# Rebalancing the first layer's attention schedule: score and key projection order on the tensor engine, and where the probability half-sums run

A Trainium2 kernel in raw Bass, reviewed for correctness before it was run.

## The reference

~~~python
import numpy as np
import jax
import jax.numpy as jnp
def _softmax(x, axis=-1):
    return jax.nn.softmax(x, axis=axis)
def _gelu(x):
    return jax.nn.gelu(x, approximate=True)
def _silu(x):
    return jax.nn.silu(x)
def _sigmoid(x):
    return jax.nn.sigmoid(x)
def _layernorm(x, axis=-1, eps=1e-05):
    m = jnp.mean(x, axis=axis, keepdims=True)
    v = jnp.var(x, axis=axis, keepdims=True)
    return (x - m) / jnp.sqrt(v + eps)
def _scatter_add(tgt, idx, src, axis=0):
    return tgt.at[idx].add(src)
def _segment_sum(src, seg, n):
    return jax.ops.segment_sum(src, seg, n)
kernel_name = 'mk_flamingo_gated_d2_seqx_r8_d456e7'
def setup_inputs(seed: int=0):
    np.random.seed(seed)
    _w = jnp.asarray
    def _rec_inputs():
        import jax
        import jax.numpy as jnp
        _rk = jax.random.key(seed)
        x = 7.22e-05 + 1 * jax.random.normal(jax.random.fold_in(_rk, 1), (16, 64, 512), jnp.float32)
        _lenS = 64 - jax.random.randint(jax.random.fold_in(_rk, 7), (16,), 0, max(1, 64 // 4) + 1, jnp.int32)
        _lenS2 = 64 - jax.random.randint(jax.random.fold_in(_rk, 8), (16,), 0, max(1, 64 // 4) + 1, jnp.int32)
        _ctx_4096P = jax.random.normal(jax.random.fold_in(_rk, 11), (16, 16, 512), jnp.float32)
        _ctx_4096c = jax.random.dirichlet(jax.random.fold_in(_rk, 511), 0.3 * jnp.ones((16,), jnp.float32), (16, 64))
        _ctx_4096t = jnp.einsum('bsk,bkd->bsd', _ctx_4096c, _ctx_4096P)
        _ctx_4096t = _ctx_4096t * jax.lax.rsqrt(jnp.mean(jnp.square(_ctx_4096t)) + 1e-12) * 0.953939
        ctx_4096 = 4.13588e-05 + 0.999923 * (_ctx_4096t + 0.3 * jax.random.normal(jax.random.fold_in(_rk, 611), (16, 64, 512), jnp.float32))
        _g = jax.random.normal(jax.random.fold_in(_rk, 9001), (2, 2), jnp.float32)
        _g = jnp.sign(_g) * jnp.maximum(jnp.abs(_g), 1.0) + (_g == 0) * 1.0
        g_xattn = _g[0]
        g_ffn = _g[1]
        return (x, ctx_4096, g_xattn, g_ffn)
    x, ctx_4096, g_xattn, g_ffn = _rec_inputs()
    def _L0_xattn_setup():
        import jax, jax.numpy as jnp
        import numpy as np
        B, C, T = (4, 64, 512)
        DQK = 64
        key = jax.random.key(seed)
        ks = jax.random.split(key, 8)
        s = 1.0 / np.sqrt(C)
        return {'x': jax.random.normal(ks[0], (B, C, T), dtype=jnp.float32), 'init': jax.random.normal(ks[1], (B, C, T), dtype=jnp.float32), 'Wq': jax.random.normal(ks[2], (DQK, C), dtype=jnp.float32) * s, 'bq': jax.random.normal(ks[3], (DQK,), dtype=jnp.float32) * s, 'Wk': jax.random.normal(ks[4], (DQK, C), dtype=jnp.float32) * s, 'bk': jax.random.normal(ks[5], (DQK,), dtype=jnp.float32) * s, 'Wv': jax.random.normal(ks[6], (C, C), dtype=jnp.float32) * s, 'bv': jax.random.normal(ks[7], (C,), dtype=jnp.float32) * s}
    _L0_xattn_all = _L0_xattn_setup()
    _L0_xattn_in = {k: v for k, v in _L0_xattn_all.items() if k in ('Wq', 'bq', 'Wk', 'bk', 'Wv', 'bv')}
    del _L0_xattn_all
    def _L0_ffn_setup():
        import jax, jax.numpy as jnp
        import numpy as np
        B, T, D_IN, D_OUT = (8, 256, 512, 512)
        N_LORAS, RANK = (16, 32)
        SCALING = 1.0
        key = jax.random.key(seed)
        ks = jax.random.split(key, 8)
        std = 1.0 / D_IN ** 0.5
        x = jax.random.normal(ks[0], (B, T, D_IN), dtype=jnp.float32)
        idx = jax.random.randint(ks[1], (B,), 0, N_LORAS)
        gate = jax.nn.one_hot(idx, N_LORAS, dtype=jnp.float32)
        kernel = jax.random.normal(ks[2], (D_IN, D_OUT), dtype=jnp.float32) * std
        bias = jnp.zeros((D_OUT,), dtype=jnp.float32)
        lora_A = jax.random.normal(ks[3], (N_LORAS, RANK, D_IN), dtype=jnp.float32) * std
        lora_B = jax.random.normal(ks[4], (N_LORAS, D_OUT, RANK), dtype=jnp.float32) * 0.01
        lora_A_shared = jax.random.normal(ks[5], (RANK, D_IN), dtype=jnp.float32) * std
        lora_B_shared = jax.random.normal(ks[6], (D_OUT, RANK), dtype=jnp.float32) * 0.01
        return {'x': x, 'gate': gate, 'kernel': kernel, 'bias': bias, 'lora_A': lora_A, 'lora_B': lora_B, 'lora_A_shared': lora_A_shared, 'lora_B_shared': lora_B_shared}
    _L0_ffn_all = _L0_ffn_setup()
    _L0_ffn_in = {k: v for k, v in _L0_ffn_all.items() if k in ('gate', 'kernel', 'bias', 'lora_A', 'lora_B', 'lora_A_shared', 'lora_B_shared')}
    del _L0_ffn_all
    def _L1_xattn_setup():
        import jax, jax.numpy as jnp
        import numpy as np
        NUM_HEADS = 8
        def _proj(W, b, x):
            return jnp.einsum('oi,bil->bol', W, x) + b[:, None]
        key = jax.random.key(seed)
        ks = jax.random.split(key, 11)
        B, D, L = (16, 64, 512)
        s = 1.0 / np.sqrt(D).astype(np.float32)
        return {'x_query': jax.random.normal(ks[0], (B, D, L), jnp.float32), 'x_key': jax.random.normal(ks[1], (B, D, L), jnp.float32), 'x_value': jax.random.normal(ks[2], (B, D, L), jnp.float32), 'Wq': jax.random.normal(ks[3], (D, D), jnp.float32) * s, 'bq': jax.random.normal(ks[4], (D,), jnp.float32) * 0.01, 'Wk': jax.random.normal(ks[5], (D, D), jnp.float32) * s, 'bk': jax.random.normal(ks[6], (D,), jnp.float32) * 0.01, 'Wv': jax.random.normal(ks[7], (D, D), jnp.float32) * s, 'bv': jax.random.normal(ks[8], (D,), jnp.float32) * 0.01, 'Wo': jax.random.normal(ks[9], (D, D), jnp.float32) * s, 'bo': jax.random.normal(ks[10], (D,), jnp.float32) * 0.01}
    _L1_xattn_all = _L1_xattn_setup()
    _L1_xattn_in = {k: v for k, v in _L1_xattn_all.items() if k in ('Wq', 'bq', 'Wk', 'bk', 'Wv', 'bv', 'Wo', 'bo')}
    del _L1_xattn_all
    def _L1_ffn_setup():
        import jax, jax.numpy as jnp
        import numpy as np
        BLOCK_SIZE = 64
        OUT_F, IN_F = (512, 512)
        def dequantize(qweights, scales, block_size=BLOCK_SIZE):
            shape = qweights.shape
            n = qweights.size
            flat = qweights.reshape(-1)
            pad = -n % block_size
            if pad:
                flat = jnp.pad(flat, (0, pad))
            blocks = flat.reshape(-1, block_size).astype(scales.dtype) * scales
            return blocks.reshape(-1)[:n].reshape(shape)
        key = jax.random.key(seed)
        k_x, k_w, k_s, k_b = jax.random.split(key, 4)
        x = jax.random.normal(k_x, (4, 256, 512), dtype=jnp.float32)
        quantized_weights = jax.random.randint(k_w, (OUT_F, IN_F), -128, 128, dtype=jnp.int32).astype(jnp.int8)
        n_blocks = (OUT_F * IN_F + BLOCK_SIZE - 1) // BLOCK_SIZE
        scale_values = jax.random.uniform(k_s, (n_blocks, 1), minval=0.001, maxval=0.02, dtype=jnp.float32)
        bias = jax.random.normal(k_b, (OUT_F,), dtype=jnp.float32) * 0.02
        return {'x': x, 'quantized_weights': quantized_weights, 'scale_values': scale_values, 'bias': bias}
    _L1_ffn_all = _L1_ffn_setup()
    _L1_ffn_in = {k: v for k, v in _L1_ffn_all.items() if k in ('quantized_weights', 'scale_values', 'bias')}
    del _L1_ffn_all
    return {'x': x, 'ctx_4096': ctx_4096, 'g_xattn': g_xattn, 'g_ffn': g_ffn, 'L0_xattn_Wq': _L0_xattn_in['Wq'], 'L0_xattn_bq': _L0_xattn_in['bq'], 'L0_xattn_Wk': _L0_xattn_in['Wk'], 'L0_xattn_bk': _L0_xattn_in['bk'], 'L0_xattn_Wv': _L0_xattn_in['Wv'], 'L0_xattn_bv': _L0_xattn_in['bv'], 'L0_ffn_gate': _L0_ffn_in['gate'], 'L0_ffn_kernel': _L0_ffn_in['kernel'], 'L0_ffn_bias': _L0_ffn_in['bias'], 'L0_ffn_lora_A': _L0_ffn_in['lora_A'], 'L0_ffn_lora_B': _L0_ffn_in['lora_B'], 'L0_ffn_lora_A_shared': _L0_ffn_in['lora_A_shared'], 'L0_ffn_lora_B_shared': _L0_ffn_in['lora_B_shared'], 'L1_xattn_Wq': _L1_xattn_in['Wq'], 'L1_xattn_bq': _L1_xattn_in['bq'], 'L1_xattn_Wk': _L1_xattn_in['Wk'], 'L1_xattn_bk': _L1_xattn_in['bk'], 'L1_xattn_Wv': _L1_xattn_in['Wv'], 'L1_xattn_bv': _L1_xattn_in['bv'], 'L1_xattn_Wo': _L1_xattn_in['Wo'], 'L1_xattn_bo': _L1_xattn_in['bo'], 'L1_ffn_quantized_weights': _L1_ffn_in['quantized_weights'], 'L1_ffn_scale_values': _L1_ffn_in['scale_values'], 'L1_ffn_bias': _L1_ffn_in['bias']}
def reference(x, ctx_4096, g_xattn, g_ffn, L0_xattn_Wq, L0_xattn_bq, L0_xattn_Wk, L0_xattn_bk, L0_xattn_Wv, L0_xattn_bv, L0_ffn_gate, L0_ffn_kernel, L0_ffn_bias, L0_ffn_lora_A, L0_ffn_lora_B, L0_ffn_lora_A_shared, L0_ffn_lora_B_shared, L1_xattn_Wq, L1_xattn_bq, L1_xattn_Wk, L1_xattn_bk, L1_xattn_Wv, L1_xattn_bv, L1_xattn_Wo, L1_xattn_bo, L1_ffn_quantized_weights, L1_ffn_scale_values, L1_ffn_bias):
    import jax
    import jax.numpy as jnp
    def _L0_xattn_ref(x, init, Wq, bq, Wk, bk, Wv, bv):
        import jax, jax.numpy as jnp
        import numpy as np
        B, C, T = (4, 64, 512)
        DQK = 64
        q = jnp.einsum('dc,bct->btd', Wq, init) + bq
        k = jnp.einsum('dc,bct->bdt', Wk, init) + bk[None, :, None]
        R = jnp.einsum('btd,bds->bts', q, k)
        attention = jax.nn.softmax(R, axis=-1)
        v = jnp.einsum('oc,bct->bto', Wv, x) + bv
        out = jnp.einsum('bts,bsc->bct', attention, v)
        return out
    def _L0_ffn_ref(x, gate, kernel, bias, lora_A, lora_B, lora_A_shared, lora_B_shared):
        import jax, jax.numpy as jnp
        import numpy as np
        B, T, D_IN, D_OUT = (8, 256, 512, 512)
        N_LORAS, RANK = (16, 32)
        SCALING = 1.0
        base_out = jnp.matmul(x, kernel) + bias
        b = gate.shape[0]
        x_flat = x.reshape(b, -1, x.shape[-1])
        A_eff = jnp.einsum('bn,nri->bri', gate, lora_A)
        B_eff = jnp.einsum('bn,nor->bor', gate, lora_B)
        Ax = jnp.einsum('bri,bti->btr', A_eff, x_flat)
        delta_flat = jnp.einsum('bor,btr->bto', B_eff, Ax)
        Ax_s = jnp.einsum('ri,bti->btr', lora_A_shared, x_flat)
        delta_flat = delta_flat + jnp.einsum('or,btr->bto', lora_B_shared, Ax_s)
        delta = delta_flat.reshape(x.shape[:-1] + (kernel.shape[-1],))
        return base_out + (SCALING * delta).astype(base_out.dtype)
    def _L1_xattn_ref(x_query, x_key, x_value, Wq, bq, Wk, bk, Wv, bv, Wo, bo):
        import jax, jax.numpy as jnp
        import numpy as np
        NUM_HEADS = 8
        def _proj(W, b, x):
            return jnp.einsum('oi,bil->bol', W, x) + b[:, None]
        B, D, L = x_query.shape
        h = NUM_HEADS
        Lh = L // h
        q = _proj(Wq, bq, x_query)
        k = _proj(Wk, bk, x_key)
        v = _proj(Wv, bv, x_value)
        qh = q.reshape(B, D, h, Lh).transpose(2, 0, 1, 3)
        kh = k.reshape(B, D, h, Lh).transpose(2, 0, 1, 3)
        vh = v.reshape(B, D, h, Lh).transpose(2, 0, 1, 3)
        scale = 1.0 / jnp.sqrt(jnp.asarray(Lh, x_query.dtype))
        scores = jnp.einsum('hbdk,hbek->hbde', qh, kh) * scale
        p = jax.nn.softmax(scores, axis=-1)
        xh = jnp.einsum('hbde,hbek->hbdk', p, vh)
        x = xh.transpose(1, 2, 0, 3).reshape(B, D, L)
        return _proj(Wo, bo, x)
    def _L1_ffn_ref(x, quantized_weights, scale_values, bias):
        import jax, jax.numpy as jnp
        import numpy as np
        BLOCK_SIZE = 64
        OUT_F, IN_F = (512, 512)
        def dequantize(qweights, scales, block_size=BLOCK_SIZE):
            shape = qweights.shape
            n = qweights.size
            flat = qweights.reshape(-1)
            pad = -n % block_size
            if pad:
                flat = jnp.pad(flat, (0, pad))
            blocks = flat.reshape(-1, block_size).astype(scales.dtype) * scales
            return blocks.reshape(-1)[:n].reshape(shape)
        w_fp = dequantize(quantized_weights, scale_values)
        return jnp.einsum('bsi,oi->bso', x, w_fp) + bias
    x = x + jnp.tanh(g_xattn[0]) * _L0_xattn_ref(_layernorm(x, axis=-1), ctx_4096, L0_xattn_Wq, L0_xattn_bq, L0_xattn_Wk, L0_xattn_bk, L0_xattn_Wv, L0_xattn_bv)
    x = x + jnp.tanh(g_ffn[0]) * _L0_ffn_ref(_layernorm(x, axis=-1), L0_ffn_gate, L0_ffn_kernel, L0_ffn_bias, L0_ffn_lora_A, L0_ffn_lora_B, L0_ffn_lora_A_shared, L0_ffn_lora_B_shared)
    x = x + jnp.tanh(g_xattn[1]) * _L1_xattn_ref(_layernorm(x, axis=-1), ctx_4096, ctx_4096, L1_xattn_Wq, L1_xattn_bq, L1_xattn_Wk, L1_xattn_bk, L1_xattn_Wv, L1_xattn_bv, L1_xattn_Wo, L1_xattn_bo)
    x = x + jnp.tanh(g_ffn[1]) * _L1_ffn_ref(_layernorm(x, axis=-1), L1_ffn_quantized_weights, L1_ffn_scale_values, L1_ffn_bias)
    return x
_drawn_inputs = setup_inputs
def setup_inputs(seed=0):
    import zlib
    import numpy as np
    out = dict(_drawn_inputs(seed))
    spreads = {'g_ffn': (-1.0, 0.2), 'L0_ffn_bias': (0.0, 0.1)}
    factors = {'L0_xattn_bk': 64.0,
     'L0_xattn_bv': 8.0,
     'L1_xattn_bq': 35.235,
     'L1_xattn_bk': 32.774,
     'L1_xattn_bv': 61.497,
     'L1_xattn_bo': 64.0,
     'L1_ffn_bias': 60.253}
    for name, (base, spread) in spreads.items():
        noise = np.random.default_rng([zlib.crc32(name.encode()), seed]).standard_normal(out[name].shape)
        drawn = base * np.exp(spread * noise) if base else spread * noise
        out[name] = jnp.asarray(drawn.astype(out[name].dtype))
    for name, factor in factors.items():
        out[name] = (out[name] * factor).astype(out[name].dtype)
    return out
~~~

## The kernel before

This version passed the check below.

Parts that the change does not touch are left out, as marked.

~~~python
from contextlib import ExitStack
import concourse.bass as bass
from concourse import mybir
F32 = mybir.dt.float32
F32R = mybir.dt.float32r
I8 = mybir.dt.int8
I32 = mybir.dt.int32
ALU = mybir.AluOpType
ACT = mybir.ActivationFunctionType
AX = mybir.AxisListType
P = 128
C = 64
T = 512
NB = 16
PAIRS = NB * C // P
KC = T // P
H = 8
E = T // H
NL, R = 16, 32
QB_ = 64
EPS = 1e-5
Q1 = C + 1
def flamingo_two_layers(nc, a, out):
    with ExitStack() as ctx:
        def sb(name, shape, dt=F32):
            return ctx.enter_context(nc.sbuf_tensor(name, shape, dt))
        def ps(name, shape):
            return ctx.enter_context(nc.psum_tensor(name, shape, F32))
        def sem(name):
            return ctx.enter_context(nc.semaphore(name))
# ... lines 31 to 91 left out
        neg_max = sb("neg_max", [P, 2, KC])
        prob = sb("prob", [P, 2, KC, T])
        half = sb("half", [P, 2, T])
        prob_sum = sb("prob_sum", [P, 2, T])
        v0 = sb("v0", [P, KC, P])
# ... lines 97 to 145 left out
        kern_hi_done = sem("kern_hi_done")
        kern_lo_done = sem("kern_lo_done")
        gate_ready = sem("gate_ready")
        gate_done = sem("gate_done")
        mix_done = sem("mix_done")
        ae_ready = sem("ae_ready")
        ae_hi_done = sem("ae_hi_done")
        ae_lo_done = sem("ae_lo_done")
        be_ready = sem("be_ready")
        be_done = sem("be_done")
        sh_ready = sem("sh_ready")
        sh_done = sem("sh_done")
        low_b_done = sem("low_b_done")
        w1_deq_done = sem("w1_deq_done")
        w1_ready = sem("w1_ready")
        w1_hi_done = sem("w1_hi_done")
        w1_lo_done = sem("w1_lo_done")
        b1_done = sem("b1_done")
        waits_passed = sem("waits_passed")
        x_ln_in = sem("x_ln_in")
        x_res_in = sem("x_res_in")
        ctx2_in = sem("ctx2_in")
        ctx1_in = sem("ctx1_in")
        stored = sem("stored")
        bn_done = [sem(f"bn_done{i}") for i in range(4)]
        mv_done = [sem(f"mv_done{i}") for i in range(4)]
        eps_done = [sem(f"eps_done{i}") for i in range(4)]
        rstd_done = [sem(f"rstd_done{i}") for i in range(4)]
        ln_done = [sem(f"ln_done{i}") for i in range(4)]
        ca_done = sem("ca_done")
        cb_hi_done = sem("cb_hi_done")
        cb_lo_done = sem("cb_lo_done")
        qk_ready = sem("qk_ready")
        qa_done = sem("qa_done")
        qb_hi_done = sem("qb_hi_done")
        qb_lo_done = sem("qb_lo_done")
        nat_ready = sem("nat_ready")
        max_done = sem("max_done")
        row_ready = sem("row_ready")
        row_done = sem("row_done")
        tr_ready = sem("tr_ready")
        exp_done = sem("exp_done")
        v0_ready = sem("v0_ready")
        v0_done = sem("v0_done")
        num_ready = sem("num_ready")
        numer_done = sem("numer_done")
        half_done = sem("half_done")
        sum_done = sem("sum_done")
        den_ready = sem("den_ready")
        denom_done = sem("denom_done")
        recip_done = sem("recip_done")
        att_done = sem("att_done")
        x1_done = sem("x1_done")
        k1_ready = sem("k1_ready")
        k1_done = sem("k1_done")
        pn_done = sem("pn_done")
        v1_ready = sem("v1_ready")
        v1_done = sem("v1_done")
        xt_ready = sem("xt_ready")
        xt_hi_done = sem("xt_hi_done")
        xt_lo_done = sem("xt_lo_done")
        low_a_done = sem("low_a_done")
        low_ready = sem("low_ready")
        low_done = sem("low_done")
        f0_ready = sem("f0_ready")
        x2_done = sem("x2_done")
        q1_ready = sem("q1_ready")
        q1_done = sem("q1_done")
        s1_ready = sem("s1_ready")
        hmax_done = sem("hmax_done")
        shift_done = sem("shift_done")
        p1_done = sem("p1_done")
        hsum_done = sem("hsum_done")
        hrec_done = sem("hrec_done")
        pt_ready = sem("pt_ready")
        pt_done = sem("pt_done")
        o1_ready = sem("o1_ready")
        heads_done = sem("heads_done")
        wo_ready = sem("wo_ready")
        x3_done = sem("x3_done")
        x3b_done = sem("x3b_done")
        yt_ready = sem("yt_ready")
        yt_hi_done = sem("yt_hi_done")
        yt_lo_done = sem("yt_lo_done")
        f1_ready = sem("f1_ready")
        gated_done = sem("gated_done")
        x4_done = sem("x4_done")
        N_M, N_GATES, N_V0, N_ATTN1, N_LORA_A, N_LORA_B, N_FFN1 = 5, 2, 4, 14, 3, 3, 3
        x_rows = a["x"].rearrange("b c t -> (b c) t")
        c_rows = a["ctx_4096"].rearrange("b c t -> (b c) t")
        o_rows = out.rearrange("b c t -> (b c) t")
        def rows_of(dram, p):
            return dram[bass.ds(p * P, P), :]
        def whole(ap):
            return ap.rearrange("p a b -> p (a b)")
        def tail_ffn1(p):
            return (scores[1][:, 0, :], scores[0][:, 1, :], scores[0][:, 0, :])[p - PAIRS + 3]
        def ffn0_bank(A):
            return g7 if A else g6
        def low_rank_bank(A):
            return g6 if A else g7
        block = ctx.enter_context(nc.Block())
        def passed(eng):
# ... lines 249 to 260 left out
        def _(sp):
# ... lines 262 to 268 left out
            def before():
# ... lines 270 to 274 left out
                for k in range(2):
                    half = slice(C * k, C * k + C)
                    sp.dma_start(diag[half, V0, half], a["L0_xattn_Wv"]).then_inc(w_v0, 16)
                    sp.dma_start(bv0_col[half, :], a["L0_xattn_bv"].unsqueeze(1)).then_inc(w_v0, 16)
                sp.dma_start(gate_t[:], a["L0_ffn_gate"].rearrange("b n -> n b"), allow_slow_non_contiguous=True).then_inc(w_lora_a, 16)
                sp.dma_start(lora_a[:], a["L0_ffn_lora_A"].rearrange("(c n) r i -> (n r) c i", n=4)).then_inc(w_lora_a, 16)
                sp.dma_start(share_a[:], a["L0_ffn_lora_A_shared"]).then_inc(w_lora_a, 16)
                for n, name in ((WK, "L1_xattn_Wk"), (WV, "L1_xattn_Wv"), (WQ, "L1_xattn_Wq"), (WO, "L1_xattn_Wo")):
                    for k in range(2):
                        half = slice(C * k, C * k + C)
                        sp.dma_start(diag[half, n, half], a[name]).then_inc(w_attn1, 16)
                for dst, name in ((bq1_row, "L1_xattn_bq"), (bk1_row, "L1_xattn_bk")):
                    sp.dma_start(dst[:], a[name].unsqueeze(0).unsqueeze(0).broadcast_to([P, 2, C])).then_inc(w_attn1, 16)
# ... lines 288 to 324 left out
        def _(act):
# ... lines 326 to 361 left out
            def exponentials(t, b, g):
                act.wait_ge(tr_ready, t * 4 + (2 * b + g + 1))
                nc.scalar.activation(prob[:, b, 2 * g:2 * g + 2, :], scores[g][:], ACT.Exp).then_inc(exp_done, 1)
            def step(t, A, B, Cc, D, last=False):
                first = isinstance(t, int) and t == 0
# ... lines 367 to 450 left out
        def _(pe):
# ... lines 452 to 471 left out
            def effective_a(k):
# ... lines 473 to 475 left out
                elif k == 1:
                    pe.wait_ge(diag_done, 5)
                else:
                    pe.wait_ge(ae_lo_done, k - 1)
                for c in range(KC):
# ... lines 481 to 494 left out
            def turn_w1(k):
                pe.wait_ge(w1_deq_done, KC)
                if k < 2:
                    pe.wait_ge(exp_done, 4)
                else:
                    pe.wait_ge(w1_lo_done, k - 1)
                for o in range(KC):
# ... lines 502 to 511 left out
            def make_qk(t):
                pe.wait_ge(cb_lo_done, t + 1)
                pe.wait_ge(ca_done, t + 1)
                if isinstance(t, int) and t == 0:
                    pe.wait_ge(m_done, 3)
                else:
                    pe.wait_ge(numer_done, t)
                    pe.wait_ge(denom_done, t)
                for b in range(2):
                    to = (bank_a, bank_b)[b][0:Q1, :]
                    mm(to, m_hi[:], cb[:, b, :], start=True, stop=False)
                    mm(to, m_lo[:], ca[0:C, b, :], start=False, stop=True).then_inc(qk_ready, 1)
            def natural(t, b, g):
                pe.wait_ge(qa_done, t * 2 + (b + 1))
                if b == 0 and not (isinstance(t, int) and t == 0):
                    if g == 0:
                        pe.wait_ge(k1_done, t)
                        pe.wait_ge(v1_done, t)
                    else:
                        pe.wait_ge(exp_done, t * 4)
                        if isinstance(t, int) and t == 1:
                            pe.wait_ge(w1_lo_done, KC)
# ... lines 534 to 539 left out
            def max_rows(t, b):
                pe.wait_ge(max_done, t * 4 + (2 * b + 2))
                if b == 0:
                    pe.wait_ge(qb_lo_done, t * 2 + 2)
                else:
                    pe.wait_ge(row_done, t * 2 + 1)
                for c in range(KC):
                    last = nc.tensor.transpose(bank_b[0:1, c * P:c * P + P], neg_max[:, b, c:c + 1], ident[:])
                last.then_inc(row_ready, 1)
            def transposed(t, b, g):
# ... lines 550 to 552 left out
                if b == 0:
                    pe.wait_ge(max_done, t * 4 + (g + 3))
                else:
                    pe.wait_ge(exp_done, t * 4 + (g + 1))
                for j in range(2):
                    c = 2 * g + j
# ... lines 559 to 568 left out
            def numerator(t, chunks):
                pe.wait_ge(v0_done, t + 1)
                for c in chunks:
                    if c % 2 == 0:
                        pe.wait_ge(exp_done, t * 4 + (3 + c // 2))
                    for b in range(2):
                        last = mm(bank_a[C * b:C * b + C, :], v0[:, c, C * b:C * b + C], prob[:, b, c, :],
                                  start=(c == 0), stop=(c == KC - 1))
                return last
            def denominator(t):
# ... lines 579 to 582 left out
                last.then_inc(den_ready, 1)
            def make_k1(t):
                pe.wait_ge(ctx1_in, t * 16 + 16)
                pe.wait_ge(exp_done, t * 4 + 3)
                for c in range(KC):
                    last = mm(scores[0][:, 0, c * P:c * P + P], ctx1[:, c * P:c * P + P], diag_t[:, WK, :], start=True, stop=True)
# ... lines 589 to 656 left out
            def project(t, bank):
                pe.wait_ge(heads_done, t - 1)
                mm(bank, diag_t[:, WO, :], heads[:], start=True, stop=True).then_inc(wo_ready, 1)
            def turn_y(t, A, B):
                pe.wait_ge(ln_done[3], t - 1)
                if B and not A:
                    pe.wait_ge(low_done, t)
                for c in range(KC):
                    last = nc.tensor.transpose(g7[:, c * P:c * P + P], norm[3][:, c * P:c * P + P], ident[:])
                last.then_inc(yt_ready, 1)
            def ffn1(p, bank, chunks):
                pe.wait_ge(yt_lo_done, p + 1)
                for c in chunks:
                    for n, (x, w) in enumerate(((yt_hi, w1_hi), (yt_hi, w1_lo), (yt_lo, w1_hi))):
                        last = mm(bank, x[:, c, :], w[:, c, :], start=(c == 0 and n == 0), stop=(c == KC - 1 and n == 2))
                return last
            def step(t, A, B, Cc, D, last=False):
                first = isinstance(t, int) and t == 0
                if A:
                    make_qk(t)
                if D:
                    ffn1(t - 3, g7, range(KC)).then_inc(f1_ready, 1)
                if B and not A:
                    pe.wait_ge(exp_done, 4 * PAIRS)
                    ffn1(PAIRS - 3, tail_ffn1(PAIRS - 3), [0, 1])
                if B:
                    turn_x(t, Cc)
                if Cc and not A:
                    project(t, scores[1][:, 1, :])
                if A:
                    natural(t, 0, 0)
                if A:
                    natural(t, 0, 1)
                if first:
                    gate_and_wv0()
                if B and not A:
                    ffn1(PAIRS - 3, tail_ffn1(PAIRS - 3), [2])
                if A and B:
                    if D:
                        pe.wait_ge(gated_done, t - 2)
                    ffn0_hi(t, ffn0_bank(A))
                if A:
                    natural(t, 1, 0)
                if B:
                    low_rank(t, low_rank_bank(A))
                if A:
                    max_rows(t, 0)
                if Cc and A:
                    pe.wait_ge(low_done, t)
                    project(t, g6)
                if A:
                    natural(t, 1, 1)
                if first:
                    effective_a(0)
                    turn_diag()
                if B and not A:
                    ffn0_hi(t, ffn0_bank(A))
                if B:
                    ffn0_lo(t, ffn0_bank(A))
                if B and not A:
                    ffn1(PAIRS - 3, tail_ffn1(PAIRS - 3), [3]).then_inc(f1_ready, 1)
                if A:
                    transposed(t, 0, 0)
                    max_rows(t, 1)
                    make_v0(t)
                if first:
                    effective_a(1)
                if A:
                    transposed(t, 0, 1)
                if Cc and not B:
                    ffn1(PAIRS - 2, tail_ffn1(PAIRS - 2), [3]).then_inc(f1_ready, 1)
                if A:
                    transposed(t, 1, 0)
                if Cc:
                    turn_y(t, A, B)
                if B and not A:
                    pe.wait_ge(v1_done, PAIRS)
                    ffn1(PAIRS - 2, tail_ffn1(PAIRS - 2), [0])
                if B:
                    make_q1(t)
                if A:
                    transposed(t, 1, 1)
                if first:
                    effective_a(2)
                if B:
                    head_scores(t, Cc)
                if B and not A:
                    ffn1(PAIRS - 2, tail_ffn1(PAIRS - 2), [1, 2])
                if A:
                    numerator(t, [0, 1])
                    make_k1(t)
                if first:
                    turn_w1(0)
                    turn_w1(1)
                    effective_a(3)
                if A:
                    denominator(t)
                    numerator(t, [2])
                if first:
                    shared()
                    turn_w1(2)
                    turn_w1(3)
                if B:
                    turn_probs(t)
                if A:
                    numerator(t, [3]).then_inc(num_ready, 1)
                if A:
                    make_v1(t)
                if first:
                    effective_b()
                if B:
                    head_values(t)
                if Cc and not B:
                    ffn1(PAIRS - 1, tail_ffn1(PAIRS - 1), range(KC)).then_inc(f1_ready, 1)
            run(pe, before, step)
        @block.vector
        def _(dve):
            v = nc.vector
            def ln_stats(i, src, count):
                v.bn_stats(stats[i][:], src[:]).then_inc(bn_done[i], 1)
                ln_mean_var(i, count)
            def ln_mean_var(i, count):
                dve.wait_ge(bn_done[i], count)
                passed(dve)
                v.bn_aggr(mean_var[i][:], stats[i][:]).then_inc(mv_done[i], 1)
            def ln_apply(i, src, count):
                dve.wait_ge(rstd_done[i], count)
                v.tensor_scalar(norm[i][:], src[:], mean_var[i][:, 0:1], rstd[i][:], ALU.subtract,
                                ALU.mult).then_inc(ln_done[i], 1)
            def add_pairs(t, b):
                dve.wait_ge(half_done, t * 4 + (2 * b + 2))
                v.tensor_tensor(prob_sum[:, b, :], half[:, 0, :], half[:, 1, :], ALU.add).then_inc(sum_done, 1)
            def before():
                v.memset(diag[0:C, :, C:P], 0.0)
                v.memset(diag[C:P, :, 0:C], 0.0)
                v.memset(ca[C:Q1].bitcast(F32), 1.0)
                v.memset(low[C:Q1, :], 1.0).then_inc(dve_const, 1)
                dve.wait_ge(pool_const, 2)
                v.tensor_reduce(eq_r[:], ident[:].rearrange("p (q r) -> p r q", q=4), AX.X, ALU.add).then_inc(gate_done, 1)
                v.tensor_reduce(eq_o[:], ident[:].rearrange("p (n o) -> p o n", n=NL), AX.X, ALU.add).then_inc(gate_done, 1)
                dve.wait_ge(m_ready, 1)
                v.tensor_copy(m_hi[:], bank_a[:, 0:Q1]).then_inc(m_hi_done, 1)
                dve.wait_ge(m_ready, 2)
                v.tensor_copy(qk_bias[:], bank_b[0:Q1, 0:1]).then_inc(m_done, 1)
                dve.wait_ge(m_hi_done, 1)
                v.tensor_tensor(m_lo[:], bank_a[0:C, 0:Q1], m_hi[0:C, :].bitcast(F32), ALU.subtract).then_inc(m_done, 2)
                dve.wait_ge(cb_hi_done, 1)
                v.tensor_tensor(cb[0:C], ctx2[0:C], cb[0:C].bitcast(F32), ALU.subtract).then_inc(cb_lo_done, 1)
                dve.wait_ge(x_ln_in, 16)
                ln_stats(0, x_ln, 1)
                ln_apply(0, x_ln, 1)
            def gate_and_wv0():
                dve.wait_ge(tg_done, 1)
                dve.wait_ge(gate_ready, 1)
                v.tensor_scalar(diag_t[:, V0, :], g6[:, P:2 * P], tg[:, GX0:GX0 + 1], None, ALU.mult).then_inc(diag_done, 1)
                v.tensor_scalar(bv0_col[:], bv0_col[:], tg[:, GX0:GX0 + 1], None, ALU.mult).then_inc(row_bias_done, 1)
                v.tensor_copy(gate_p[:], g6[:, 0:5 * PAIRS]).then_inc(gate_done, 1)
                dve.wait_ge(gate_done, 3)
                v.tensor_tensor(mix_a[:], gate_p[:, 0:KC * PAIRS].unsqueeze(2).broadcast_to([P, KC * PAIRS, R]),
                                eq_r[:].unsqueeze(1).broadcast_to([P, KC * PAIRS, R]), ALU.mult).then_inc(mix_done, 1)
                v.tensor_tensor(mix_b[:], gate_p[:, KC * PAIRS:].unsqueeze(2).broadcast_to([P, PAIRS, PAIRS]),
                                eq_o[:].unsqueeze(1).broadcast_to([P, PAIRS, PAIRS]), ALU.mult).then_inc(mix_done, 1)
            def turned_diag():
                dve.wait_ge(diag_ready, 1)
                for n in (WQ, WK, WV):
                    v.tensor_copy(diag_t[:, n, :], g7[:, (n - 1) * P:n * P]).then_inc(diag_done, 1)
                v.tensor_scalar(diag_t[:, WO, :], g7[:, (WO - 1) * P:WO * P], tg[:, GX1:GX1 + 1], None,
                                ALU.mult).then_inc(diag_done, 1)
                v.tensor_scalar(bo_col[:], bo_col[:], tg[:, GX1:GX1 + 1], None, ALU.mult).then_inc(row_bias_done, 1)
            def effective_a(k):
                dve.wait_ge(ae_hi_done, k + 1)
                v.tensor_tensor(ae_lo[:, :, k, :], gen[:, k % 2, 0:PAIRS * R].rearrange("p (b r) -> p b r", b=PAIRS),
                                ae_hi[:, :, k, :].bitcast(F32), ALU.subtract).then_inc(ae_lo_done, 1)
            def shared():
                dve.wait_ge(ae_hi_done, KC + 1)
                v.tensor_tensor(low_a_lo[:, :, R:2 * R], g6[:, 0:P].rearrange("p (k r) -> p k r", k=KC),
                                low_a_hi[:, :, R:2 * R].bitcast(F32), ALU.subtract).then_inc(ae_lo_done, 1)
                dve.wait_ge(sh_ready, 2)
# ... lines 835 to 850 left out
            def effective_b(q):
                dve.wait_ge(be_ready, 1)
                v.tensor_copy(low_b[0:R].rearrange("r b (a m q) -> r (b a) m q", a=PAIRS, q=4)[:, :, :, q],
                              gen[R * q:R * q + R].rearrange("r g (m x) -> r x (g m)", x=C)).then_inc(be_done, 1)
            def output_projected(t, bank, again):
                dve.wait_ge(wo_ready, t - 1)
                if again:
                    dve.wait_ge(x3b_done, t - 2)
                v.scalar_tensor_tensor(out=x3[:], in0=bank, scalar=bo_col[:], in1=x2[:], op0=ALU.add,
                                       op1=ALU.add).then_inc(x3_done, 1)
            def turned_y(t):
                dve.wait_ge(yt_hi_done, t - 1)
                v.tensor_tensor(whole(yt_lo[:]), g7, whole(yt_hi[:]).bitcast(F32), ALU.subtract).then_inc(yt_lo_done, 1)
            def finish(p):
                dve.wait_ge(x3b_done, p + 1)
                dve.wait_ge(stored, 16 * (p + 1))
                dve.wait_ge(f1_ready, p + 1)
                v.scalar_tensor_tensor(out=x4[:], in0=tail_ffn1(p), scalar=tg[:, GF1:GF1 + 1], in1=x3b[:],
                                       op0=ALU.mult, op1=ALU.add).then_inc(x4_done, 1)
            def maximum(t, b, g):
                dve.wait_ge(nat_ready, t * 4 + (2 * b + g + 1))
                v.tensor_reduce(neg_max[:, b, 2 * g:2 * g + 2], scores[g][:], AX.X, ALU.max,
                                negate=True).then_inc(max_done, 1)
            def invert_denominator(t):
                dve.wait_ge(denom_done, t + 1)
                v.reciprocal(recip[:], denom[:]).then_inc(recip_done, 1)
            def shift_row(t, b):
                dve.wait_ge(row_ready, t * 2 + (b + 1))
                v.tensor_tensor(qa[C:Q1, b, :], bank_b[0:1, :], qa[C:Q1, b, :].bitcast(F32), ALU.add).then_inc(row_done, 1)
            def step(t, A, B, Cc, D, last=False):
                first = isinstance(t, int) and t == 0
                if A:
                    for b in range(2):
                        dve.wait_ge(qa_done, t * 2 + (b + 1))
                        v.scalar_tensor_tensor(out=qb[C:P, b, :], in0=(bank_a, bank_b)[b][0:C, :], scalar=qk_bias[0:C, :],
                                               in1=qa[0:C, b, :].bitcast(F32), op0=ALU.add, op1=ALU.subtract).then_inc(qb_lo_done, 1)
                if B:
                    dve.wait_ge(xt_hi_done, t)
                    v.tensor_tensor(whole(xt_lo[:]), g6, whole(xt_hi[:]).bitcast(F32), ALU.subtract).then_inc(xt_lo_done, 1)
                if A:
                    maximum(t, 0, 0)
                    maximum(t, 0, 1)
                if first:
                    gate_and_wv0()
                if A:
                    maximum(t, 1, 0)
                    shift_row(t, 0)
                if Cc:
                    output_projected(t, g6 if A else scores[1][:, 1, :], D or not A)
                if A:
                    maximum(t, 1, 1)
                if isinstance(t, int) and t == 1:
                    spread_shared_b()
                if first:
                    effective_a(0)
                    turned_diag()
                if Cc:
                    dve.wait_ge(x3_done, t - 1)
                    ln_stats(3, x3, t - 1)
                if B and not A:
                    ln_apply(3, x3, t - 1)
                if B:
                    dve.wait_ge(f0_ready, t)
                    v.scalar_tensor_tensor(out=x2[:], in0=ffn0_bank(A), scalar=tg[:, GF0:GF0 + 1], in1=x1[:], op0=ALU.mult,
                                           op1=ALU.add).then_inc(x2_done, 1)
                    dve.wait_ge(x2_done, t)
                    v.bn_stats(stats[2][:], x2[:]).then_inc(bn_done[2], 1)
                    if A:
                        shift_row(t, 1)
                    ln_mean_var(2, t)
                if Cc and not B:
                    finish(PAIRS - 2)
                if A and not B:
                    shift_row(t, 1)
                if Cc and (A or not B):
                    ln_apply(3, x3, t - 1)
                if first:
                    dequantise_w1()
                    effective_a(1)
                if B and not A:
                    turned_y(t)
                if B:
                    ln_apply(2, x2, t)
                if A and not last:
                    dve.wait_ge(x_ln_in, t * 16 + 32)
                    ln_stats(0, x_ln, t + 2)
                if Cc and (A or not B):
                    turned_y(t)
                if B:
                    dve.wait_ge(q1_ready, t)
                    v.tensor_tensor(q1t[:], g6.rearrange("p (k m) -> p k m", k=KC),
                                    whole(bq1_row[:]).unsqueeze(1).broadcast_to([P, KC, P]), ALU.add).then_inc(q1_done, 1)
                if B and not A:
                    finish(PAIRS - 3)
                if A:
                    add_pairs(t, 0)
                if A and not last:
                    dve.wait_ge(v0_ready, t + 1)
                    ln_apply(0, x_ln, t + 2)
                if B:
                    dve.wait_ge(s1_ready, t)
                    s1 = gen[:, :, 0:H // 2 * E].rearrange("p g (h e) -> p g h e", e=E)
                    v.tensor_reduce(head_max[:].rearrange("p (g h) -> p g h", g=2), s1, AX.X, ALU.max).then_inc(hmax_done, 1)
                    dve.wait_ge(hmax_done, t)
                    v.tensor_tensor(shifted[:].rearrange("p (g h) e -> p g h e", g=2), s1,
                                    head_max[:].rearrange("p (g h) -> p g h", g=2).unsqueeze(3).broadcast_to([P, 2, H // 2, E]),
                                    ALU.subtract).then_inc(shift_done, 1)
                if A:
                    add_pairs(t, 1)
                if first:
                    effective_a(2)
                    turned_w1(0)
                    turned_w1(1)
                    effective_a(3)
                    invert_denominator(t)
                    shared()
                    turned_w1(2)
                    turned_w1(3)
                if B:
                    dve.wait_ge(p1_done, t)
                    v.tensor_reduce(head_sum[:], prob1[:], AX.X, ALU.add).then_inc(hsum_done, 1)
                    dve.wait_ge(hsum_done, t)
                    v.reciprocal(head_rec[:], head_sum[:]).then_inc(hrec_done, 1)
                    dve.wait_ge(hrec_done, t)
                    v.tensor_tensor(prob1[:], prob1[:], head_rec[:].unsqueeze(2).broadcast_to([P, H, E]),
                                    ALU.mult).then_inc(pn_done, 1)
                if Cc and not B:
                    finish(PAIRS - 1)
                if A:
                    if not first:
                        invert_denominator(t)
                    dve.wait_ge(recip_done, t + 1)
                    dve.wait_ge(numer_done, t + 1)
                    v.tensor_tensor(att[:], numer[:], recip[:], ALU.mult).then_inc(att_done, 1)
                    dve.wait_ge(att_done, t + 1)
                    dve.wait_ge(x_res_in, t * 16 + 16)
                    if isinstance(t, int) and t == 0:
                        dve.wait_ge(row_bias_done, 1)
                    v.scalar_tensor_tensor(out=x1[:], in0=att[:], scalar=bv0_col[:], in1=x_res[:],
                                           op0=ALU.add, op1=ALU.add).then_inc(x1_done, 1)
                    dve.wait_ge(x1_done, t + 1)
                    ln_stats(1, x1, t + 1)
                    if first:
                        effective_b(0)
                        effective_b(1)
                    dve.wait_ge(k1_ready, t + 1)
                    v.tensor_tensor(k1t[:], scores[0][:, 0, :].rearrange("p (k m) -> p k m", k=KC),
                                    whole(bk1_row[:]).unsqueeze(1).broadcast_to([P, KC, P]), ALU.add).then_inc(k1_done, 1)
                    ln_apply(1, x1, t + 1)
            run(dve, before, step)
        @block.gpsimd
        def _(pool):
            g = nc.gpsimd
            def ln_rstd(i, count):
                pool.wait_ge(mv_done[i], count)
                passed(pool)
                g.tensor_scalar(var_eps[i][:], mean_var[i][:, 1:2], EPS, 1.0, ALU.add, ALU.mult).then_inc(eps_done[i], 1)
                pool.wait_ge(eps_done[i], count)
                g.tensor_tensor(rstd[i][:], var_eps[i][:], neg_half[:], ALU.pow).then_inc(rstd_done[i], 1)
            def add_pair(t, b, k):
                if k == 0 and not (b == 0 and isinstance(t, int) and t == 0):
                    pool.wait_ge(sum_done, t * 2 + b)
                pool.wait_ge(exp_done, t * 4 + (2 * b + k + 1))
                g.tensor_tensor(half[:, k, :], prob[:, b, 2 * k, :], prob[:, b, 2 * k + 1, :], ALU.add).then_inc(half_done, 1)
            def split_ctx_low(p):
                pool.wait_ge(cb_hi_done, p + 1)
                g.tensor_tensor(cb[0:C], ctx2[0:C], cb[0:C].bitcast(F32), ALU.subtract).then_inc(cb_lo_done, 1)
            def before():
                g.memset(neg_half[:], -0.5)
                g.memset(ones[:], 1.0)
                g.memset(low_a_hi[:, :, 2 * R:].bitcast(F32), 0.0)
                g.memset(low_a_lo[:, :, 2 * R:].bitcast(F32), 0.0)
                g.memset(sel_a[:], 0.0).then_inc(pool_zero, 1)
                g.memset(sel_b[:], 0.0).then_inc(pool_zero, 1)
                g.memset(ident[:], 0.0).then_inc(pool_zero, 1)
                pool.wait_ge(pool_zero, 3)
                g.affine_select(out=ident[:], in_=ident[:], compare_op=ALU.not_equal, fill=1.0, base=0,
                                pattern=[[-1, P]], channel_multiplier=1).then_inc(pool_const, 1)
                g.affine_select(out=sel_a[:], in_=sel_a[:], compare_op=ALU.not_equal, fill=1.0, base=0,
                                pattern=[[-4, KC], [-1, 4], [0, R]], channel_multiplier=1)
                g.affine_select(out=sel_b[:], in_=sel_b[:], compare_op=ALU.not_equal, fill=1.0, base=0,
                                pattern=[[-1, NL], [0, PAIRS]], channel_multiplier=1).then_inc(pool_const, 1)
                ln_rstd(0, 1)
            def step(t, A, B, Cc, D, last=False):
                first = isinstance(t, int) and t == 0
                if B:
                    if isinstance(t, int) and t == 1:
                        pool.wait_ge(ae_lo_done, 5)
                        pool.wait_ge(ae_hi_done, 5)
                    else:
                        pool.wait_ge(low_ready, t - 1)
                    for full, part in ((ae_hi, low_a_hi), (ae_lo, low_a_lo)):
                        g.tensor_copy(part[:, :, 0:R],
                                      full[:].rearrange("p b k r -> p (b k r)")[:, bass.ds((t - 1) * KC * R, KC * R)]
                                      .rearrange("p (k r) -> p k r", k=KC).bitcast(F32)).then_inc(low_a_done, 1)
                if D:
                    pool.wait_ge(x3b_done, t - 2)
                    pool.wait_ge(gated_done, t - 2)
                    pool.wait_ge(stored, t * 16 - 32)
                    g.tensor_tensor(x4[:], ffn1_gated[:], x3b[:], ALU.add).then_inc(x4_done, 1)
                if Cc:
                    ln_rstd(3, t - 1)
                if B:
                    ln_rstd(2, t)
                if A:
                    add_pair(t, 0, 0)
                    add_pair(t, 0, 1)
                if A and not last:
                    ln_rstd(0, t + 2)
                if A:
                    add_pair(t, 1, 0)
                    add_pair(t, 1, 1)
                if A and not last:
                    split_ctx_low(t + 1)
                if Cc:
                    if isinstance(t, int) and t == 2:
                        pool.wait_ge(b1_done, 1)
                    if not A:
                        pool.wait_ge(x4_done, t - 2)
                    g.tensor_tensor(x3b[:], x3[:], b1_row[:], ALU.add).then_inc(x3b_done, 1)
                if first:
                    pool.wait_ge(kern_hi_done, 1)
                    g.tensor_tensor(kern_lo[:], kern[:], kern_hi[:].bitcast(F32), ALU.subtract).then_inc(kern_lo_done, 1)
                if A:
                    ln_rstd(1, t + 1)
            run(pool, before, step)
_INS = ["x", "ctx_4096", "g_xattn", "g_ffn", "L0_xattn_Wq", "L0_xattn_bq", "L0_xattn_Wk", "L0_xattn_bk",
        "L0_xattn_Wv", "L0_xattn_bv", "L0_ffn_gate", "L0_ffn_kernel", "L0_ffn_bias", "L0_ffn_lora_A",
        "L0_ffn_lora_B", "L0_ffn_lora_A_shared", "L0_ffn_lora_B_shared", "L1_xattn_Wq", "L1_xattn_bq",
        "L1_xattn_Wk", "L1_xattn_bk", "L1_xattn_Wv", "L1_xattn_bv", "L1_xattn_Wo", "L1_xattn_bo",
        "L1_ffn_quantized_weights", "L1_ffn_scale_values", "L1_ffn_bias"]
def kernel(**inputs):
    import numpy as _np
    import concourse.bacc as _bacc
    from concourse import mybir as _mybir
    from concourse.bass_utils import run_bass_kernel_spmd as _run
    nc = _bacc.Bacc("TRN2", target_bir_lowering=False, num_devices=1)
    arrays, args = {}, {}
    for name in _INS:
        arr = _np.ascontiguousarray(inputs[name])
        if arr.dtype == _np.int8:
            arr = arr.view(_np.int32)
        arrays[f"in_{name}"] = arr
        args[name] = nc.dram_tensor(f"in_{name}", arr.shape, _mybir.dt.from_np(arr.dtype), kind="ExternalInput").ap()
    out = nc.dram_tensor("out_x", (NB, C, T), _mybir.dt.float32, kind="ExternalOutput").ap()
    flamingo_two_layers(nc, args, out)
    r = _run(nc, [arrays], core_ids=[0])
    return r.results[0]["out_x"]
~~~

## The change

The change shortens the critical path of each pipeline trip. The last natural-score product and its row maximum now run ahead of the output projection, so the transposed scores can start earlier, and the second layer's key projection fills the tensor engine before the head scores. The fourth pairwise sum of probabilities moves from GpSimd to the Vector engine with its own semaphore, so GpSimd makes three half-sums per trip instead of four.

~~~diff
--- before.py
+++ after.py
@@ -189,8 +189,9 @@
         v0_done = sem("v0_done")
         num_ready = sem("num_ready")
         numer_done = sem("numer_done")
         half_done = sem("half_done")
+        last_half_done = sem("last_half_done")
         sum_done = sem("sum_done")
         den_ready = sem("den_ready")
         denom_done = sem("denom_done")
         recip_done = sem("recip_done")
@@ -700,13 +701,12 @@
                 if B:
                     low_rank(t, low_rank_bank(A))
                 if A:
                     max_rows(t, 0)
+                    natural(t, 1, 1)
                 if Cc and A:
                     pe.wait_ge(low_done, t)
                     project(t, g6)
-                if A:
-                    natural(t, 1, 1)
                 if first:
                     effective_a(0)
                     turn_diag()
                 if B and not A:
@@ -737,15 +737,16 @@
                 if A:
                     transposed(t, 1, 1)
                 if first:
                     effective_a(2)
+                if A:
+                    make_k1(t)
                 if B:
                     head_scores(t, Cc)
                 if B and not A:
                     ffn1(PAIRS - 2, tail_ffn1(PAIRS - 2), [1, 2])
                 if A:
                     numerator(t, [0, 1])
-                    make_k1(t)
                 if first:
                     turn_w1(0)
                     turn_w1(1)
                     effective_a(3)
@@ -782,10 +783,17 @@
             def ln_apply(i, src, count):
                 dve.wait_ge(rstd_done[i], count)
                 v.tensor_scalar(norm[i][:], src[:], mean_var[i][:, 0:1], rstd[i][:], ALU.subtract,
                                 ALU.mult).then_inc(ln_done[i], 1)
+            def add_last_pair(t):
+                dve.wait_ge(exp_done, t * 4 + 4)
+                v.tensor_tensor(half[:, 1, :], prob[:, 1, 2, :], prob[:, 1, 3, :], ALU.add).then_inc(last_half_done, 1)
             def add_pairs(t, b):
-                dve.wait_ge(half_done, t * 4 + (2 * b + 2))
+                if b == 0:
+                    dve.wait_ge(half_done, t * 3 + 2)
+                else:
+                    dve.wait_ge(half_done, t * 3 + 3)
+                    dve.wait_ge(last_half_done, t + 1)
                 v.tensor_tensor(prob_sum[:, b, :], half[:, 0, :], half[:, 1, :], ALU.add).then_inc(sum_done, 1)
             def before():
                 v.memset(diag[0:C, :, C:P], 0.0)
                 v.memset(diag[C:P, :, 0:C], 0.0)
@@ -894,12 +902,12 @@
                     gate_and_wv0()
                 if A:
                     maximum(t, 1, 0)
                     shift_row(t, 0)
+                if A:
+                    maximum(t, 1, 1)
                 if Cc:
                     output_projected(t, g6 if A else scores[1][:, 1, :], D or not A)
-                if A:
-                    maximum(t, 1, 1)
                 if isinstance(t, int) and t == 1:
                     spread_shared_b()
                 if first:
                     effective_a(0)
@@ -946,8 +954,10 @@
                     add_pairs(t, 0)
                 if A and not last:
                     dve.wait_ge(v0_ready, t + 1)
                     ln_apply(0, x_ln, t + 2)
+                if A:
+                    add_last_pair(t)
                 if B:
                     dve.wait_ge(s1_ready, t)
                     s1 = gen[:, :, 0:H // 2 * E].rearrange("p g (h e) -> p g h e", e=E)
                     v.tensor_reduce(head_max[:].rearrange("p (g h) -> p g h", g=2), s1, AX.X, ALU.max).then_inc(hmax_done, 1)
@@ -1058,9 +1068,8 @@
                 if A and not last:
                     ln_rstd(0, t + 2)
                 if A:
                     add_pair(t, 1, 0)
-                    add_pair(t, 1, 1)
                 if A and not last:
                     split_ctx_low(t + 1)
                 if Cc:
                     if isinstance(t, int) and t == 2:
~~~

## The check

The check is the build for the chip, then a run in the instruction-level simulator with its race detector on. The run must end, and the outputs must be finite and agree with the reference within bounds. The ways it can end:

A. it passes
B. a data race: two accesses to the same memory (SBUF, PSUM or DRAM) that nothing orders, a PSUM bank conflict among them
C. a semaphore race: a wait that different increments can meet, or an increment or clear that is not ordered with a wait and can change what the wait sees
D. deadlock or hang: instructions wait on each other for ever, whether the build finds the cycle, the simulator stops, or the run times out
E. NaN or inf turns up in an output or on the way
F. wrong values: finite, but they differ from the reference by more than the check allows
G. a read of memory that was never written or still holds another tile's data, or an access out of bounds
H. the build refuses the kernel: no space, an operand or instruction that the hardware rules do not allow, or a check of the builder such as low-precision accumulation
I. the chip stops the program with an error

## The review, before the run

**`half` and its semaphores.** This is the largest change.
- GpSimd now increments `half_done` three times per trip: (0,0), (0,1), (1,0). The waits are `t * 3 + 2` and `t * 3 + 3`. At t=0 they are 2 and 3, and at t=7 they are 23 and 24 of 24 increments. All come from one in-order engine.
- `last_half_done` rises once per trip and is awaited at `t + 1`, which covers the Vector read-after-write on `half[:, 1, :]`.
- Pool's (t,0,1) write precedes the Vector write of the same half, because `add_pairs(t, 0)` waited for `half_done`.
- Pool's next write to `half[:, 1, :]` follows its `sum_done` wait at `2(t+1)`, made in the k=0 call. That value needs `add_pairs(t, 1)` to have finished.
- Pool's (t,1,0) write to `half[:, 0, :]` waits `sum_done >= 2t+1`.

**Least trusted: write-after-read on the Vector engine.** `add_pairs(t, 0)` reads `half[:, 1, :]`, then `add_last_pair(t)` overwrites it.
- No semaphore joins them; `exp_done` comes from ScalarE. On the last trip they are adjacent.
- Program order must carry this. The Trainium skill's VectorE page warns of stale same-engine read-after-write, but says the next op starts only after the earlier pipe drains. An earlier read should therefore be finished before the later write.
- Pool similarly reads `x3b` for `x4` and later rewrites it in a steady trip without waiting for `x4_done`, though a later Pool semaphore wait lies between.

**`prob` reuse.** The Vector engine now reads `prob[:, 1, 2:4]`. The next exponentials follow transposes issued after `make_qk`, which waits `denom_done >= t`. The denominator depends on both `prob_sum` halves, hence on `add_last_pair`. Ordered.

**`make_k1` before `head_scores`.**
- It writes `scores[0][:, 0, :]`; the last reader is exponential (1,0). `pe.wait_ge(exp_done, t * 4 + 3)` covers it.
- On the first trip `diag_t[:, WK, :]` is ready, because `effective_a(1)` waits `diag_done >= 5` earlier on PE.
- `k1_ready` no longer implies that `head_scores(t)` has finished reading the old `k1t`. The Vector engine has already passed `s1_ready >= t` and `numer_done >= t+1` before it overwrites `k1t`, so the lost ordering is replaced.
- `scores[1]`, read by exponential (1,1), is a separate tensor. The first-trip `turn_w1` calls still follow and keep their waits.

**Natural (1,1) before `project`, maximum (1,1) before `output_projected`.** Both engines moved consistently.
- `nat_ready` and `max_done` still count (0,0), (0,1), (1,0), (1,1).
- `max_done >= 4t+4` formerly also implied that `g6` had been read by `output_projected`. The next visible use of `g6` is the query projection, whose input `norm[2]` comes from `ln_apply(2)`, later than that read on the Vector queue. The wait inside `make_q1` is not shown.
- `shift_row(t, 0)` needs `max_rows(t, 0)`, which still precedes natural (1,1).

**Deadlock.** Vector now waits for `exp_done >= 4t+4` before it serves `s1_ready`, and PE waits for `4t+3` before `head_scores`.
- Both are safe if ScalarE runs exponentials (1,0) and (1,1) before the head exponential that needs `shift_done`. That order is not shown.
- `transposed(t, 1, 1)` precedes both new waits on PE, so the exponentials' inputs exist. The earlier placement of `add_pairs(t, 1)` before the `p1_done` wait fits the safe order.
- `ctx1` must also arrive without SP waiting for current-trip head work; the SP load order is hidden too.
- On trip 0 the earlier version already waited for all four exponentials at this place.

**Other checks.** The sum is the same fp32 add, so numerics do not change. The tensor operands match in shape and start partition. One more semaphore stays below the 256 on the core, of which some are reserved, by the visible count. `t * 3` is the first non-power-of-two multiplier in the visible waits, but should lower like the others.

Chances: A 76%, B 11%, C 2%, D 8%, E 0.5%, F 1%, G 0.5%, H 1%, I 0%.

Forecast: A

## The result

The version failed with a data race.

~~~text
RaceCondition: Single-core race (core 0)
WRITE(half) without proper synchronization with prior op READ(half) which is DVE instruction #41, but this WRITE is only synchronized with DVE instructions through #40.
Prior Instruction I-1746 : DVE TensorTensor wait:S[half_done]>=2 out=[dt.float32@prob_sum_set:[[1024, 128], [1, 512]]] in=[dt.float32@half_set:[[1024, 128], [1, 512]], dt.float32@half_set+512:[[1024, 128], [1, 512]]] op=AluOpType.add  update:S[sum_done]++1
Current Instruction I-1751 : DVE TensorTensor wait:S[exp_done]>=4 out=[dt.float32@half_set+512:[[1024, 128], [1, 512]]] in=[dt.float32@prob_set+3072:[[4096, 128], [1, 512]], dt.float32@prob_set+3584:[[4096, 128], [1, 512]]] op=AluOpType.add  update:S[last_half_done]++1
~~~

## The repair

A later version passed the same check. Against the failing version:

~~~diff
--- before.py
+++ after.py
@@ -780,18 +780,19 @@
                 dve.wait_ge(bn_done[i], count)
                 passed(dve)
                 v.bn_aggr(mean_var[i][:], stats[i][:]).then_inc(mv_done[i], 1)
             def ln_apply(i, src, count):
                 dve.wait_ge(rstd_done[i], count)
                 v.tensor_scalar(norm[i][:], src[:], mean_var[i][:, 0:1], rstd[i][:], ALU.subtract,
                                 ALU.mult).then_inc(ln_done[i], 1)
             def add_last_pair(t):
                 dve.wait_ge(exp_done, t * 4 + 4)
+                dve.wait_ge(sum_done, t * 2 + 1)
                 v.tensor_tensor(half[:, 1, :], prob[:, 1, 2, :], prob[:, 1, 3, :], ALU.add).then_inc(last_half_done, 1)
             def add_pairs(t, b):
                 if b == 0:
                     dve.wait_ge(half_done, t * 3 + 2)
                 else:
                     dve.wait_ge(half_done, t * 3 + 3)
                     dve.wait_ge(last_half_done, t + 1)
                 v.tensor_tensor(prob_sum[:, b, :], half[:, 0, :], half[:, 1, :], ALU.add).then_inc(sum_done, 1)
             def before():
~~~

## Why

The change moved the fourth pairwise sum from GpSimd to the Vector engine. On the way it lost the wait that protected `half[:, 1, :]`.

Before the change, every write to `half` came from GpSimd. `add_pair(t, 1, 0)` ran first, and its `k == 0` branch executed `pool.wait_ge(sum_done, t * 2 + b)`, which is `2t + 1`. `add_pair(t, 1, 1)` followed on the same in-order queue, so its write also came after `add_pairs(t, 0)` had read both halves.

After the change, `add_last_pair(t)` writes `half[:, 1, :]` on the Vector engine. Its only wait is `dve.wait_ge(exp_done, t * 4 + 4)`. That wait protects the reads of `prob`. It says nothing about the earlier read of `half`.

The message fits the first trip. The prior instruction waits `half_done` >= 2, which is `t * 3 + 2` at t = 0. The current one waits `exp_done` >= 4, which is `t * 4 + 4` at t = 0. The first is `add_pairs(0, 0)` and the second is `add_last_pair(0)`. The write goes to `half_set+512`, which is `half[:, 1, :]`, the second input of the earlier add.

The phrase "through #40" can also be traced.
- On trip 0 the Vector instruction directly before `add_pairs(0, 0)` is the `bn_aggr` of `ln_stats(0, x_ln, t + 2)`.
- Between the two adds, `ln_apply(0, x_ln, t + 2)` waits `rstd_done[0]` >= 2. GpSimd raises that from `ln_rstd(0, 2)`, which waits for `mv_done[0]`, the completion of that `bn_aggr`.
- So this wait proves completion up to the instruction before the read, consistent with #40 and one short of #41.
- `v0_ready` and `exp_done` evidently carry nothing later.
- The GpSimd step that does wait for `sum_done` >= 1 is `add_pair(0, 1, 0)`. The Vector engine learns of it only at `half_done` >= 3 in `add_pairs(0, 1)`, after the unsafe write.

The visible Vector code has the same gap on every trip. On the last trip `ln_apply` is skipped and the two adds are adjacent. The run reports only the first pair.

The repair is one line, `dve.wait_ge(sum_done, t * 2 + 1)`, in `add_last_pair`. `add_pairs` raises `sum_done` twice per trip, first for b = 0. The value `2t + 1` is reached exactly when `add_pairs(t, 0)` completes, and `add_pairs(t, 1)` comes later on the same queue. At t = 0 the value is 1; at t = 7 it is 15. The awaited instruction is earlier in the same queue, so the line adds no cycle of waits. It restores the `sum_done` condition the old GpSimd path had. It is a real ordering and not a silencing of the check.

The repair leaves alone the `t * 3` counts, `last_half_done`, the earlier `natural(t, 1, 1)` and `maximum(t, 1, 1)`, and the earlier `make_k1(t)`. Since the one-line repair passes, none of them caused this failure or hid another that the check finds.

The evidence does not settle which left-out waits on ScalarE and the tensor engine shape the sync state on later trips. It also does not show whether the unordered write ever changed a value.

## On a chip

Nothing shown settles it. The Trainium skill's VectorE page measures stale same-engine read-after-write with no semaphore, but gives no measurement of a write following an earlier read. Its account of the pipeline flush, and both adds streaming the same range in the same order, make harm look unlikely, but the page also says that flush is not a data-visibility fence and that some next ops start earlier.

## The review in hindsight

The review found the exact pair, called it least trusted and wrote "No semaphore joins them; `exp_done` comes from ScalarE." It then closed the doubt with "Program order must carry this" and gave B 11%. The fault was in sight, but the wrong letter was chosen.

The closing step rested on "the next op starts only after the earlier pipe drains". The same page calls that gap no data-visibility fence and adds that a next op that is not held starts earlier. The check is also a race detector, so plausible pipeline behaviour was not enough; a semaphore path was needed.

The `x3b` comparison should have pointed the other way. The Pool waits between its two accesses include `eps_done` waits on Pool instructions issued after the read, so they reach past the read, and the check accepted that pair. Tracing the waits between the two `half` accesses the same way gives, on trip 0, `rstd_done[0]`, which reaches only to the `bn_aggr` before the read.

The old code was a second sign. `add_pair(t, 1, 1)` stood behind the `sum_done` wait of `add_pair(t, 1, 0)`, and the moved copy in `add_last_pair` had no counterpart.

The counts and the clearances of `prob`, `k1t` and the changed order agree with the repaired run.

## What to carry to other kernels

When an operation moves to another engine, list the waits it inherited from earlier instructions on its old queue and restate each one it still needs on the new queue. Check write-after-read on the same engine as well as read-after-write: here the check did not accept program order alone on the Vector engine. For such a pair, trace every wait between the two accesses to the last own-engine instruction it proves complete; if none of the waits reaches the read and no explicit drain stands between the two accesses, the pair is unordered to this check.
